# A change to a kernel

A Trainium2 kernel in raw Bass. Each change is traced through the code before it is run; then its result is given, and at the end why.

## The inputs

The reference program's inputs, by name, type and shape:

~~~text
x: float32 [16, 256, 512]
ctx_2048: float32 [16, 256, 512]
L0_xattn_ssm_kernel: float32 [32, 512]
L0_xattn_D: float32 [32]
L0_ffn_router_w: float32 [512, 8]
L0_ffn_Wa: float32 [8, 512, 128]
L0_ffn_Wb: float32 [8, 128, 512]
~~~

## The kernel

This version passes the check below. Parts that the changes do not touch are left out, as marked.

~~~python
from contextlib import ExitStack
import concourse.bass as bass
from concourse import mybir
F32 = mybir.dt.float32
F32R = mybir.dt.float32r
ALU = mybir.AluOpType
ACT = mybir.ActivationFunctionType
AX_X = mybir.AxisListType.X
P = 128
B = 16
HD = 8
H = 32
L = 512
NB = L // P
HALF = 2
BH = B // HALF
CH = HD * BH
REC = 36 * BH
D4 = 3 * CH
D0 = D4 + CH // 2
QREC = REC + 3 * BH
CREC = CH + 3 * BH
NREC = NB * HALF
G = 4
NG = H // G
HEADS = 2
E = 8
RANK = 128
EPS = 1e-5
HUGE = 3.0e38
PAD = P + L
PARTS = [(0, 0), (0, 1), (1, 0)]
TH = HEADS * P
USES = E + HEADS
FRONT = [[], [], [("T", 0)], [("T", 1)], [], [("L", 0)], [("R", 0)], []]
BACK = [[("S", 0), ("S", 1)], [("S", 2), ("S", 3)], [("S", 4), ("S", 5)], [("S", 6), ("S", 7)],
        [("O", (0, 0))], [("O", (0, 1))], [("O", (1, 0))], [("O", (1, 1))]]
def head(g, s):
    return g * G + s
def loads(g, s, ring):
    return g * (G // ring) + s // ring + 1
def before(g, s, n):
    return isinstance(g, int) and head(g, s) < n
def exists(g, s):
    return not isinstance(g, int) or 0 <= head(g, s) < H
def half_no(g, j):
    return HEADS * g + j
def half_exists(g, j):
    return not isinstance(g, int) or 0 <= half_no(g, j) < H // HEADS
def half_before(g, j, n):
    return isinstance(g, int) and half_no(g, j) < n
def tile(j, i):
    return (HEADS * j + i) % G
def expert_steps(g, s, r):
    j, p = s // HEADS, s % HEADS * NB + r
    back = [(what, j - 2, n) for what, n in BACK[p]] if half_exists(g, j - 2) else []
    front = [(what, j - 1, n) for what, n in FRONT[p]] if half_exists(g, j - 1) else []
    return back + front
SUMS = 9
ROUTE = 19
def build(nc, x_t, c_t, taps, skip, w_r, w_a, w_b, consts, out_t):
    padded = [nc.dram_tensor(f"padded_taps_{part}", [H, PAD], F32, kind="Internal").ap() for part in ("high", "low")]
    combine = nc.dram_tensor("combine_weights", [E, TH], F32, kind="Internal").ap()
    with ExitStack() as ctx:
        def sb(name, shape, dt=F32):
            return ctx.enter_context(nc.sbuf_tensor(name, shape, dt))
        def parts(name, shape):
            high = sb(name + "_high", shape, F32R)
            place = nc.sbuf_base
            low = sb(name + "_low", shape, F32R)
            return (high, low), nc.alloc_sbuf_tensor_at(name, shape, F32, offset=place)
        def sem(name):
            return ctx.enter_context(nc.semaphore(name))
        def bank(name):
            return ctx.enter_context(nc.psum_tensor(name, [P, 512], F32))
# ... lines 76 to 78 left out
        wa, wa_f = parts("wa", [P, NB, E, RANK])
# ... lines 80 to 84 left out
        toep = [sb(f"toep{k}", [P, 2, L], F32R) for k in range(2)]
# ... lines 86 to 102 left out
        rlen = sb("rlen", [P, G])
        xn = sb("xn", [P, L])
        junk = xn
        xn_t = [sb(f"xn_t{k}", [P, 2, NB, TH], F32R) for k in range(2)]
        res = sb("res", [P, G, L])
        lg = sb("lg", [P, 6, HEADS, E])
        red = sb("red", [P, 6, HEADS])
        ex = sb("ex", [P, HEADS, E])
        comb = sb("comb", [P, HEADS, E])
        comb_t = sb("comb_t", [E, TH])
        cw = sb("cw", [P, E, TH])
        hs, hw = parts("hidden", [P, E, TH])
        y_ps = [[bank(f"y{i}{f}") for f in range(HALF)] for i in range(2)]
        t_ps = bank("t_ps")
        m_ps = bank("m_ps")
        e_ps = [bank("e0"), bank("e1")]
# ... lines 119 to 124 left out
        s_t = [sem(f"toep_loaded{i}") for i in range(2)]
# ... lines 126 to 136 left out
        s_res, s_xn, s_xT, s_xev = sem("residual_kept"), sem("xn_ready"), sem("xn_transposed"), sem("xn_high")
        s_xlo = sem("xn_low")
        s_lg, s_rt, s_ex = sem("logits"), sem("routing_steps"), sem("exp_done")
        s_cT, s_cS, s_cD = sem("combine_transposed"), sem("combine_in_sbuf"), sem("combine_written")
        s_cw = [sem(f"combine_spread{k}") for k in range(2)]
        s_hh, s_hl = sem("hidden_high"), sem("hidden_low")
        s_e, s_eu = sem("expert_done"), sem("expert_used")
        s_out = [sem(f"stored{i}") for i in range(G)]
        weights = [(wr[:, :, 0], wr[:, :, 1], wr_f[:])] + [[k[:, c] for k in (*wa, wa_f)] for c in range(NB)]
        weights += [[k[:, n:n + 2] for k in (*wb, wb_f)] for n in range(0, E, 2)]
        WEIGHTS = [(0, 1, 2), (3, 4), (5, 6), (7, 8)]
        block = ctx.enter_context(nc.Block())
        def run(eng, group):
            group(0)
            group(1)
            with eng.Fori(2, NG - 1) as g:
                group(g)
            group(NG - 1)
            group(NG)
        @block.sync
        def _(sp):
            def load_x(g, s):
                if not before(g, s, G):
                    sp.wait_ge(s_res, head(g, s) - G + 1)
                    sp.wait_ge(s_xn, head(g, s) - G + 1)
                sp.dma_start(x_in[:, s % G, :], x_t[head(g, s)]).then_inc(s_x[s % G], 16)
            def load_c(g, s):
                if not before(g, s, 2):
                    sp.wait_ge(s_prod, head(g, s) - 1)
                sp.dma_start(c_in[:, s % 2], c_t[head(g, s)].rearrange("p (n c) -> p n c", n=NREC))\
                    .then_inc(s_c[s % 2], 16)
            def load_toeplitz(g, s):
                if not before(g, s, 2):
                    sp.wait_ge(s_y, NB * (head(g, s) - 1))
                for k in range(2):
                    sp.dma_start(toep[k][:, s % 2, :].bitcast(F32), bass.AP(padded[k].tensor, head(g, s) * PAD + 1, [[1, P], [1, L]]))\
                        .then_inc(s_t[s % 2], 16)
            sp.dma_start(kp[:, P:PAD], taps).then_inc(s_taps, 16)
            sp.dma_start(skips[:], skip).then_inc(s_taps, 16)
            load_c(0, 0)
            load_x(0, 0)
            sp.dma_start(cst[:], consts).then_inc(s_const, 16)
            load_x(0, 1)
            load_c(0, 1)
            sp.wait_ge(s_padd, 3)
            for k in range(2):
                sp.dma_start(padded[k], kpp[k].bitcast(F32)).then_inc(s_padw, 16)
            sp.dma_start(wr_f[:], w_r.rearrange("(c p) e -> p c e", p=P)).then_inc(s_load[0], 16)
            sp.wait_ge(s_padw, 32)
            load_toeplitz(0, 0)
            for c in range(NB):
                sp.dma_start(wa_f[:, c], w_a[:, c * P:(c + 1) * P, :].rearrange("e p n -> p e n"))\
                    .then_inc(s_load[1 + c], 16)
            for n in range(E // 2):
                part = slice(2 * n, 2 * n + 2)
                sp.dma_start(wb_f[:, part], w_b[part].rearrange("e p n -> p e n"))\
                    .then_inc(s_load[1 + NB + n], 16)
            def group(g):
                for s in range(G):
                    j = s // HEADS
                    if exists(g, s + 1):
                        load_toeplitz(g, s + 1)
                    if exists(g, s + 2):
                        load_c(g, s + 2)
                    if s % HEADS == 0 and half_exists(g, j - 3):
                        store(g, j - 3, 1)
                    if exists(g, s + 2):
                        load_x(g, s + 2)
                    if s % HEADS == 1 and half_exists(g, j - 2):
                        store(g, j - 2, 0)
                    if s % HEADS == 1 and half_exists(g, j - 1):
                        spread_combine(g, j - 1)
            def spread_combine(g, j):
                u = half_no(g, j)
                sp.wait_ge(s_cS, u + 1)
                sp.dma_start(combine, comb_t[:]).then_inc(s_cD, 16)
                sp.wait_ge(s_cD, 16 * (u + 1))
                for k in range(2):
                    part = slice(k * E // 2, (k + 1) * E // 2)
                    sp.dma_start(cw[:, part].rearrange("p e t -> p (e t)"),
                                 bass.AP(combine.tensor, k * E // 2 * TH, [[0, P], [1, E // 2 * TH]])).then_inc(s_cw[k], 16)
            def store(g, j, i):
                k = tile(j, i)
                sp.wait_ge(s_eu, USES * half_no(g, j) + E + i + 1)
                sp.dma_start(out_t[head(g, HEADS * j + i)], res[:, k, :]).then_inc(s_out[k], 16)
            run(sp, group)
            store(NG, -1, 1)
            for i in range(G):
                sp.wait_ge(s_out[i], 16 * NG)
        @block.gpsimd
        def _(pool):
            def power(out, base, done):
                nc.gpsimd.tensor_tensor(out, base, minus_half[:, 0:1], ALU.pow).then_inc(done, 1)
            def shift(out, nmean, rstd, done):
                nc.gpsimd.tensor_tensor(out, nmean, rstd, ALU.mult).then_inc(done, 1)
            def prep(g, s):
                h, k = head(g, s), s % 2
                pool.wait_ge(s_c[k], 16 * loads(g, s, 2))
                if not before(g, s, 1):
                    pool.wait_ge(s_cd, h)
                if not before(g, s, 2):
                    pool.wait_ge(s_y, NB * (h - 1))
                elif s == 1:
                    pool.wait_ge(s_padw, 32)
                c = c_in[:, k]
                sum2, sum4, sum8 = (prod[:, k, :, D0 + lo:D0 + hi] for lo, hi in ((0, 32), (32, 48), (48, 56)))
                nc.gpsimd.tensor_tensor(sum2, c[:, :, 0:32], c[:, :, 32:64], ALU.add).then_inc(s_cs, 1)
                pool.wait_ge(s_cs, 3 * h + 1)
                nc.gpsimd.tensor_tensor(sum4, sum2[:, :, 0:16], sum2[:, :, 16:32], ALU.add).then_inc(s_cs, 1)
                pool.wait_ge(s_cs, 3 * h + 2)
                nc.gpsimd.tensor_tensor(sum8, sum4[:, :, 0:8], sum4[:, :, 8:16], ALU.add).then_inc(s_cs, 1)
                pool.wait_ge(s_cs, 3 * h + 3)
                nc.gpsimd.tensor_tensor(csum[:], sum8, half[:], ALU.mult).then_inc(s_csum, 1)
                pool.wait_ge(s_csum, h + 1)
                nc.gpsimd.tensor_tensor(
                    prod[:, k, :, D0:REC].rearrange("p n (k b) -> p n k b", b=BH),
                    c[:, :, 0:CH].rearrange("p n (k b) -> p n k b", b=BH),
                    csum[:].unsqueeze(2).to_broadcast([P, NREC, HD, BH]), ALU.subtract).then_inc(s_cd, 1)
                pool.wait_ge(s_ve1, h + 1)
                power(rstd1[:, k:k + 1], ve1[:, k:k + 1], s_rstd1)
                pool.wait_ge(s_rstd1, h + 1)
                shift(shift1[:, k:k + 1], nmean1[:, k:k + 1], rstd1[:, k:k + 1], s_sh1)
            def q_sums(g, s):
                pool.wait_ge(s_qev, 2 * head(g, s) + 2)
                q = qs[:, s % 2]
                for d in (1, 2, 3):
                    nc.gpsimd.tensor_tensor(q[:, :, (d - 1) * CH:d * CH], q[:, :, D0:D0 + CH],
                                            q[:, :, D0 + d * BH:D0 + d * BH + CH], ALU.add).then_inc(s_qs, 1)
                nc.gpsimd.tensor_tensor(q[:, :, D4:D0], q[:, :, D0:D0 + 32], q[:, :, D0 + 32:D0 + 64], ALU.add)\
                    .then_inc(s_qs, 1)
            def lengths(g, s):
                h, i = head(g, s), s % G
                pool.wait_ge(s_ve2, h + 1)
                power(rstd2[:, i:i + 1], ve2[:, i:i + 1], s_rs2)
                pool.wait_ge(s_rs2, h + 1)
                shift(shift2[:, i:i + 1], nmean2[:, i:i + 1], rstd2[:, i:i + 1], s_sh2)
                pool.wait_ge(s_nn, h + 1)
                j = s // HEADS
                if not half_before(g, j, 2):
                    pool.wait_ge(s_rt, ROUTE * (half_no(g, j) - 2) + 2)
                power(rlen[:, i:i + 1], nn2[:, i:i + 1], s_rl)
            def part_sums(g, s):
                h = head(g, s)
                pool.wait_ge(s_wt, NB * (h + 1))
                if not before(g, s, 1):
                    pool.wait_ge(s_att, h)
                nc.gpsimd.tensor_tensor(att[:], w[:, :, CH:2 * CH], w[:, :, 2 * CH:D4], ALU.add).then_inc(s_d23, 1)
            nc.gpsimd.memset(minus_half[:], -0.5).then_inc(s_half, 1)
            nc.gpsimd.memset(half[:], 0.5).then_inc(s_half, 1)
            pool.wait_ge(s_half, 2)
            prep(0, 0)
            q_sums(0, 0)
            def group(g):
                for s in range(G):
                    if exists(g, s + 1):
                        prep(g, s + 1)
                    for k in WEIGHTS[head(g, s - 1)] if before(g, s, len(WEIGHTS) + 1) and head(g, s) else ():
                        pool.wait_ge(s_high, k + 1)
                        high, low, whole = weights[k]
                        nc.gpsimd.tensor_tensor(low, whole, high.bitcast(F32), ALU.subtract).then_inc(s_low, 1)
                    if exists(g, s - 1):
                        lengths(g, s - 1)
                    if exists(g, s + 1):
                        q_sums(g, s + 1)
                    if exists(g, s):
                        part_sums(g, s)
            run(pool, group)
        @block.scalar
        def _(act):
            def q_out(g, s):
                h = head(g, s)
                act.wait_ge(s_qT, h + 1)
                if not before(g, s, 2):
                    act.wait_ge(s_wt, NB * (h - 1))
                src = t_ps[:].rearrange("p (n c) -> p n c", n=NREC)
                nc.scalar.copy(qs[:, s % 2, :, D0:D0 + CH], src).then_inc(s_qev, 1)
                nc.scalar.copy(qs[:, s % 2, :, REC:QREC], src[:, :, 0:3 * BH]).then_inc(s_qev, 1)
            def moments(row, h, k, total, nmean, dev, steps, done):
                nc.scalar.activation(junk[:], row, ACT.Copy, accum_out=total[:, k:k + 1]).then_inc(steps, 1)
                act.wait_ge(steps, 2 * h + 1)
                nc.scalar.mul(nmean[:, k:k + 1], total[:, k:k + 1], -1.0 / L).then_inc(steps, 1)
                act.wait_ge(steps, 2 * h + 2)
                nc.scalar.activation(junk[:], row, ACT.Square, bias=nmean[:, k:k + 1], accum_out=dev[:, k:k + 1])\
                    .then_inc(done, 1)
            def moments1(g, s):
                h, k = head(g, s), s % 2
                act.wait_ge(s_x[s % G], 16 * loads(g, s, G))
                if not before(g, s, 2):
                    act.wait_ge(s_qn, h - 1)
                if not before(g, s, 3):
                    act.wait_ge(s_dev2, h - 2)
                elif h:
                    act.wait_ge(s_dev1, h)
                moments(x_in[:, s % G, :], h, k, total1, nmean1, dev1, s_mo1, s_dev1)
            def moments2(g, s):
                h, i = head(g, s), s % G
                act.wait_ge(s_x2, h + 1)
                act.wait_ge(s_dev1, min(h + 3, H) if isinstance(g, int) else h + 3)
                moments(x_in[:, i, :], h, i, total2, nmean2, dev2, s_mo2, s_dev2)
            def split_pairs(g, s):
                h, k = head(g, s), s % 2
                act.wait_ge(s_prod, h + 1)
                nc.scalar.copy(pair[0][:, k], prod[:, k]).then_inc(s_ph, 1)
            def norm(out, row, rstd, shift, done):
                nc.scalar.activation(out, row, ACT.Identity, bias=shift, scale=rstd).then_inc(done, 1)
            def norm_q(g, s):
                h, k = head(g, s), s % 2
                act.wait_ge(s_sh1, h + 1)
                if not before(g, s, 1):
                    act.wait_ge(s_qT, h)
                norm(qn[:], x_in[:, s % G, :], rstd1[:, k:k + 1], shift1[:, k:k + 1], s_qn)
            def norm_x(g, j, i):
                k, n = tile(j, i), half_no(g, j) * HEADS + i
                act.wait_ge(s_sh2, n + 1)
                if i == 0:
                    act.wait_ge(s_dev2, n + 2)
                if not (half_before(g, j, 1) and i == 0):
                    act.wait_ge(s_xT, n)
                norm(xn[:], x_in[:, k, :], rstd2[:, k:k + 1], shift2[:, k:k + 1], s_xn)
            def keep(g, j, i):
                k, n = tile(j, i), head(g, HEADS * j + i)
                act.wait_ge(s_x2, n + 1)
                if not half_before(g, j, 2):
                    act.wait_ge(s_out[k], 16 * (g + j // 2))
                nc.scalar.copy(res[:, k, :], x_in[:, k, :]).then_inc(s_res, 1)
            def xn_out(g, j, i):
                act.wait_ge(s_xT, half_no(g, j) * HEADS + i + 1)
                if not half_before(g, j, 2):
                    act.wait_ge(s_e, USES * (half_no(g, j) - 2) + E)
                nc.scalar.copy(xn_t[0][:, j % 2, :, i * P:(i + 1) * P], m_ps[:].rearrange("p (c t) -> p c t", c=NB))\
                    .then_inc(s_xev, 1)
            def exponentials(g, j):
                act.wait_ge(s_rt, ROUTE * half_no(g, j) + 5)
                nc.scalar.activation(ex[:], lg[:, 1], ACT.Exp).then_inc(s_ex, 1)
            def combine_out(g, j):
                act.wait_ge(s_cT, half_no(g, j) + 1)
                if not half_before(g, j, 1):
                    act.wait_ge(s_cD, 16 * half_no(g, j))
                nc.scalar.copy(comb_t[:], m_ps[0:E, 0:TH]).then_inc(s_cS, 1)
            def hidden_high(g, j, e):
                act.wait_ge(s_eu, USES * half_no(g, j) + e + 2)
                nc.scalar.copy(hs[0][:, e:e + 2, :], hw[:, e:e + 2, :]).then_inc(s_hh, 1)
            def front(step, g, s, *n):
                if half_exists(g, s // HEADS - 1):
                    step(g, s // HEADS - 1, *n)
            def back(step, g, s, *n):
                if half_exists(g, s // HEADS - 2):
                    step(g, s // HEADS - 2, *n)
            def split_weights(g, s):
                for k in WEIGHTS[head(g, s)] if before(g, s, len(WEIGHTS)) else ():
                    act.wait_ge(s_load[k], 16)
                    nc.scalar.copy(weights[k][0], weights[k][2]).then_inc(s_high, 1)
            def even_head(g, s):
                if exists(g, s + 1):
                    moments1(g, s + 1)
                front(keep, g, s, 0)
                if exists(g, s + 1):
                    norm_q(g, s + 1)
                back(hidden_high, g, s, 0)
                if exists(g, s - 1):
                    moments2(g, s - 1)
                front(norm_x, g, s, 0)
                if exists(g, s + 1):
                    q_out(g, s + 1)
                back(hidden_high, g, s, 2)
                if exists(g, s + 1):
                    split_pairs(g, s + 1)
                front(xn_out, g, s, 0)
                front(norm_x, g, s, 1)
                back(hidden_high, g, s, 4)
                front(xn_out, g, s, 1)
                split_weights(g, s)
# ... lines 409 to 423 left out
            def group(g):
                for s in range(G):
                    (odd_head if s % HEADS else even_head)(g, s)
# ... lines 427 to 432 left out
        def _(pe):
            def transpose_blocks(out, block_of, done):
                for n in range(NB):
                    turned = pe.matmul(out[:, n * P:(n + 1) * P], block_of(n), ident, start=(n == 0),
                                       stop=(n == NB - 1), is_transpose=True, skip_group_check=True)
                turned.then_inc(done, 1)
            def turn_q(g, s):
                h = head(g, s)
                pe.wait_ge(s_qn, h + 1)
                if not before(g, s, 2):
                    pe.wait_ge(s_x2, h - 1)
                transpose_blocks(t_ps, lambda n: qn[:, n * P:(n + 1) * P], s_qT)
            def convolve(g, s, r):
                h = head(g, s)
                if r == 0:
                    pe.wait_ge(s_t[s % 2], 32 * loads(g, s, 2))
                    pe.wait_ge(s_pair, h + 1)
                if not (before(g, s, 1) and r < 2):
                    pe.wait_ge(s_wt, NB * h + r - 1)
                for f in range(HALF):
                    for n in range(r + 1):
                        for a, b in PARTS:
                            product = pe.matmul(y_ps[r % 2][f][:, 0:REC], toep[a][:, s % 2, (r - n) * P:(r - n + 1) * P],
                                                pair[b][:, s % 2, n * HALF + f, :], start=(n == 0 and (a, b) == PARTS[0]),
                                                stop=(n == r and (a, b) == PARTS[-1]))
                product.then_inc(s_y, 1)
            def turn_attention(g, s):
                h = head(g, s)
                pe.wait_ge(s_sum, SUMS * (h + 1))
                pe.wait_ge(s_qev, 2 * min(h + 2, H) if isinstance(g, int) else 2 * (h + 2))
                transpose_blocks(t_ps, lambda n: att[:, n * HALF:(n + 1) * HALF, :], s_att)
            def turn_x(g, j, i):
                n = half_no(g, j) * HEADS + i
                pe.wait_ge(s_xn, n + 1)
                if i > 0:
                    pe.wait_ge(s_xlo, n)
                elif not half_before(g, j, 1):
                    pe.wait_ge(s_cS, half_no(g, j))
                transpose_blocks(m_ps, lambda b: xn[:, b * P:(b + 1) * P], s_xT)
            def logits(g, j):
                pe.wait_ge(s_xlo, HEADS * (half_no(g, j) + 1))
                if half_before(g, j, 1):
                    pe.wait_ge(s_low, 1)
                for i in range(HEADS):
                    for n in range(NB):
                        for a in range(2):
                            product = pe.matmul(m_ps[:, 2 * i * E:(2 * i + 2 - a) * E], xn_t[a][:, j % 2, n, i * P:(i + 1) * P],
                                                wr[:, n, 0:2 - a, :], start=(i == 0 and n == 0 and a == 0),
                                                stop=(i == HEADS - 1 and n == NB - 1 and a == 1), skip_group_check=True)
                product.then_inc(s_lg, 1)
            def turn_combine(u):
                pe.wait_ge(s_rt, ROUTE * (u + 1))
                for i in range(HEADS):
                    turned = pe.matmul(m_ps[0:E, i * P:(i + 1) * P], comb[:, i, :], ident, start=(i == 0),
                                       stop=(i == HEADS - 1), is_transpose=True, skip_group_check=True)
                turned.then_inc(s_cT, 1)
            def expert_bank(g, j, use):
                if use >= 2 or not half_before(g, j, 1):
                    pe.wait_ge(s_eu, USES * half_no(g, j) + use - 1)
            def hidden(g, j, e):
                if e == 0 and half_before(g, j, 1):
                    pe.wait_ge(s_low, 1 + NB)
                expert_bank(g, j, e)
                for c in range(NB):
                    for a, b in PARTS:
                        product = pe.matmul(e_ps[e % 2][:, 0:TH], wa[a][:, c, e, :], xn_t[b][:, j % 2, c, :],
                                            start=(c == 0 and (a, b) == PARTS[0]), stop=(c == NB - 1 and (a, b) == PARTS[-1]))
                product.then_inc(s_e, 1)
            def outputs(g, j, i, part):
                if part == 0:
                    expert_bank(g, j, E + i)
                if i == 0 and half_before(g, j, 1):
                    pe.wait_ge(s_low, len(weights))
                if i == 0:
                    pe.wait_ge(s_hl, E // 2 * half_no(g, j) + E // 4 * (part + 1))
                experts = range(part * E // 2, (part + 1) * E // 2)
                for e in experts:
                    for a, b in PARTS:
                        product = pe.matmul(e_ps[i][:], hs[a][:, e, i * P:(i + 1) * P], wb[b][:, e, :],
                                            start=(e == 0 and (a, b) == PARTS[0]), stop=(e == E - 1 and (a, b) == PARTS[-1]))
                if part == 1:
                    product.then_inc(s_e, 1)
            def experts(g, s, r):
                for what, j, n in expert_steps(g, s, r):
                    if what == "T":
                        turn_x(g, j, n)
                    if what == "L":
                        logits(g, j)
                    if what == "R":
                        turn_combine(half_no(g, j))
                    if what == "S":
                        hidden(g, j, n)
                    if what == "O":
                        outputs(g, j, *n)
            def group(g):
                for s in range(G):
                    for r in range(NB):
                        if exists(g, s):
                            convolve(g, s, r)
                        if r == 1 and exists(g, s - 1):
                            turn_attention(g, s - 1)
                        if r == 2 and exists(g, s + 1):
                            turn_q(g, s + 1)
                        experts(g, s, r)
            pe.wait_ge(s_const, 16)
            turn_q(0, 0)
            run(pe, group)
        @block.vector
        def _(dve):
            def var_eps(h, k, dev, ve, s_dev, s_ve):
                dve.wait_ge(s_dev, h + 1)
                nc.vector.tensor_scalar(ve[:, k:k + 1], dev[:, k:k + 1], 1.0 / L, EPS, ALU.mult, ALU.add).then_inc(s_ve, 1)
            def products_1(g, s):
                if before(g, s, 2) and s == 1:
                    dve.wait_ge(s_padw, 32)
                dve.wait_ge(s_c[s % 2], 16 * loads(g, s, 2))
                product(s, 1)
                product(s, 2)
            def product(s, d):
                c = c_in[:, s % 2]
                nc.vector.tensor_tensor(prod[:, s % 2, :, (d - 1) * CH:d * CH], c[:, :, 0:CH],
                                        c[:, :, d * BH:d * BH + CH], ALU.mult)
            def products_2(g, s):
                c, p = c_in[:, s % 2], prod[:, s % 2]
                product(s, 3)
                nc.vector.tensor_tensor(p[:, :, D4:D0], c[:, :, 0:32], c[:, :, 32:64], ALU.mult)
            def products_3(g, s):
                h = head(g, s)
                c, p = c_in[:, s % 2], prod[:, s % 2]
                dve.wait_ge(s_cd, h + 1)
                nc.vector.scalar_tensor_tensor(p[:, :, D0:REC], p[:, :, D0:REC], 2.0, c[:, :, 0:CH], ALU.mult, ALU.mult)\
                    .then_inc(s_prod, 1)
            def split_pairs(g, s):
                h, k = head(g, s), s % 2
                dve.wait_ge(s_ph, h + 1)
                nc.vector.tensor_tensor(pair[1][:, k], prod[:, k], pair[0][:, k].bitcast(F32), ALU.subtract)\
                    .then_inc(s_pair, 1)
            def weigh(g, s, r):
                h = head(g, s)
                dve.wait_ge(s_y, NB * h + r + 1)
                if r == 0:
                    dve.wait_ge(s_qs, NB * (h + 1))
                    if not before(g, s, 1):
                        dve.wait_ge(s_sum, SUMS * h)
                for f in range(HALF):
                    n = r * HALF + f
                    weighted = nc.vector.tensor_tensor(w[:, n, :], y_ps[r % 2][f][:, 0:REC], qs[:, s % 2, n, 0:REC], ALU.mult)
                weighted.then_inc(s_wt, 1)
            def sum_pairs(g, s, part):
# ... lines 582 to 585 left out
                def add(out, in0, in1, after):
                    if after:
                        dve.wait_ge(s_sum, first + after)
                    nc.vector.tensor_tensor(out, in0, in1, ALU.add).then_inc(s_sum, 1)
                if part == 0:
                    dve.wait_ge(s_wt, NB * (h + 1))
                    add(a, a, w[:, :, 0:CH], 0)
                    add(a2, a2, w[:, :, D4:D0].unsqueeze(2).to_broadcast([P, NREC, 2, CH // 2]), 1)
                if part == 1:
                    dve.wait_ge(s_d23, h + 1)
                    add(a, a, att[:], 2)
                for d in {0: (), 1: (1,), 2: (2, 3)}[part]:
# ... lines 598 to 601 left out
            def residual(g, s):
                h, i = head(g, s), s % G
                dve.wait_ge(s_att, h + 1)
                nc.vector.tensor_tensor(x_in[:, i, :], t_ps[:], x_in[:, i, :], ALU.add).then_inc(s_x2, 1)
            def lengths(g, s):
                h, i = head(g, s), s % G
                dve.wait_ge(s_rs2, h + 1)
                nc.vector.scalar_tensor_tensor(nn[:, i:i + 1], rstd2[:, i:i + 1], rstd2[:, i:i + 1], dev2[:, i:i + 1],
                                               ALU.mult, ALU.mult).then_inc(s_nn0, 1)
                dve.wait_ge(s_nn0, h + 1)
                nc.vector.tensor_scalar(nn2[:, i:i + 1], nn[:, i:i + 1], 1e-24, None, ALU.max).then_inc(s_nn, 1)
            def xn_low(g, j, i):
                dve.wait_ge(s_xev, HEADS * half_no(g, j) + i + 1)
                cols = slice(i * P, (i + 1) * P)
                nc.vector.tensor_tensor(xn_t[1][:, j % 2, :, cols], m_ps[:].rearrange("p (c t) -> p c t", c=NB),
                                        xn_t[0][:, j % 2, :, cols].bitcast(F32), ALU.subtract).then_inc(s_xlo, 1)
            def scale_logits(g, j):
                u, k = half_no(g, j), tile(j, 0)
                dve.wait_ge(s_lg, u + 1)
                dve.wait_ge(s_rl, HEADS * (u + 1))
                for part in range(2):
                    nc.vector.tensor_tensor(lg[:, 4 + part], m_ps[:, 0:2 * HEADS * E].rearrange("p (i k e) -> p i k e", i=HEADS, e=E)[:, :, part],
                                            rlen[:, k:k + HEADS].unsqueeze(2).to_broadcast([P, HEADS, E]), ALU.mult)\
                        .then_inc(s_rt, 1)
            def route(g, j):
                scale_logits(g, j)
                u = half_no(g, j)
                first = ROUTE * u
                done = [2]
                wide = lambda a: a.unsqueeze(2).to_broadcast([P, HEADS, E])
                lower = preference.unsqueeze(1).to_broadcast([P, HEADS, E])
                def step(ins):
                    done[0] += 1
                    ins.then_inc(s_rt, 1)
                    dve.wait_ge(s_rt, first + done[0])
                dve.wait_ge(s_rt, first + 2)
                step(nc.vector.tensor_tensor(lg[:, 0], lg[:, 4], lg[:, 5], ALU.add))
                step(nc.vector.tensor_reduce(red[:, 0], lg[:, 0], AX_X, ALU.max))
                step(nc.vector.tensor_tensor(lg[:, 1], lg[:, 0], wide(red[:, 0]), ALU.subtract))
                step(nc.vector.scalar_tensor_tensor(lg[:, 2], lg[:, 1], 0.0, lower, ALU.is_ge, ALU.mult))
                step(nc.vector.tensor_reduce(red[:, 1], lg[:, 2], AX_X, ALU.max))
                step(nc.vector.tensor_tensor(lg[:, 3], lg[:, 2], wide(red[:, 1]), ALU.is_equal))
                step(nc.vector.scalar_tensor_tensor(lg[:, 4], lg[:, 3], -HUGE, lg[:, 1], ALU.mult, ALU.add))
                step(nc.vector.tensor_reduce(red[:, 2], lg[:, 4], AX_X, ALU.max))
                step(nc.vector.tensor_tensor(lg[:, 5], lg[:, 4], wide(red[:, 2]), ALU.is_equal))
                step(nc.vector.tensor_tensor(lg[:, 2], lg[:, 5], lower, ALU.mult))
                step(nc.vector.tensor_reduce(red[:, 3], lg[:, 2], AX_X, ALU.max))
                step(nc.vector.tensor_tensor(lg[:, 4], lg[:, 2], wide(red[:, 3]), ALU.is_equal))
                step(nc.vector.tensor_tensor(lg[:, 0], lg[:, 3], lg[:, 4], ALU.add))
                dve.wait_ge(s_ex, u + 1)
                step(nc.vector.tensor_tensor(lg[:, 5], ex[:], lg[:, 0], ALU.mult))
                step(nc.vector.reduce_sum(red[:, 4], lg[:, 5], AX_X))
                step(nc.vector.reciprocal(red[:, 5], red[:, 4]))
                step(nc.vector.tensor_tensor(comb[:], lg[:, 5], wide(red[:, 5]), ALU.mult))
            def weigh_hidden(g, j, e):
                u = half_no(g, j)
                dve.wait_ge(s_e, USES * u + e + 1)
                dve.wait_ge(s_cw[e // (E // 2)], 16 * (u + 1))
                nc.vector.tensor_tensor(hw[:, e, :], e_ps[e % 2][:, 0:TH], cw[:, e, :], ALU.mult)\
                    .then_inc(s_eu, 1)
            def finish(g, j, i):
                k = tile(j, i)
                dve.wait_ge(s_e, USES * half_no(g, j) + E + i + 1)
                dve.wait_ge(s_res, head(g, HEADS * j + i) + 1)
                nc.vector.tensor_tensor(res[:, k, :], e_ps[i][:], res[:, k, :], ALU.add).then_inc(s_eu, 1)
            nc.vector.memset(kp[:, 0:P], 0.0)
            dve.wait_ge(s_taps, 32)
            nc.vector.tensor_tensor(kp[:, P:P + 1], kp[:, P:P + 1], skips[:], ALU.add).then_inc(s_padd, 1)
            dve.wait_ge(s_padd, 1)
            nc.vector.tensor_copy(kpp[0], kp).then_inc(s_padd, 1)
            dve.wait_ge(s_padd, 2)
            nc.vector.tensor_tensor(kpp[1], kp, kpp[0].bitcast(F32), ALU.subtract).then_inc(s_padd, 1)
            var_eps(0, 0, dev1, ve1, s_dev1, s_ve1)
            products_1(0, 0)
            products_2(0, 0)
            products_3(0, 0)
            split_pairs(0, 0)
            def hidden_low(g, j, e):
                dve.wait_ge(s_hh, E // 2 * half_no(g, j) + e // 2 + 1)
                nc.vector.tensor_tensor(hs[1][:, e:e + 2, :], hw[:, e:e + 2, :],
                                        hs[0][:, e:e + 2, :].bitcast(F32), ALU.subtract).then_inc(s_hl, 1)
            def front(step, g, s, *n):
                if half_exists(g, s // HEADS - 1):
                    step(g, s // HEADS - 1, *n)
            def back(step, g, s, *n):
                if half_exists(g, s // HEADS - 2):
                    step(g, s // HEADS - 2, *n)
            def even_head(g, s):
                this, following, preceding = exists(g, s), exists(g, s + 1), exists(g, s - 1)
                if following:
                    var_eps(head(g, s + 1), (s + 1) % 2, dev1, ve1, s_dev1, s_ve1)
                if preceding:
                    sum_pairs(g, s - 1, 2)
                if this:
                    weigh(g, s, 0)
                back(weigh_hidden, g, s, 0)
                back(weigh_hidden, g, s, 1)
                if following:
                    products_1(g, s + 1)
                if preceding:
                    residual(g, s - 1)
                back(hidden_low, g, s, 0)
                back(weigh_hidden, g, s, 2)
                if this:
                    weigh(g, s, 1)
                back(weigh_hidden, g, s, 3)
                if following:
                    products_2(g, s + 1)
                if preceding:
                    var_eps(head(g, s - 1), (s - 1) % G, dev2, ve2, s_dev2, s_ve2)
                if following:
                    products_3(g, s + 1)
                if preceding:
                    lengths(g, s - 1)
                if this:
                    weigh(g, s, 2)
                back(hidden_low, g, s, 2)
                back(weigh_hidden, g, s, 4)
                if following:
                    split_pairs(g, s + 1)
                back(weigh_hidden, g, s, 5)
                front(xn_low, g, s, 0)
                back(hidden_low, g, s, 4)
                if this:
                    weigh(g, s, 3)
                back(weigh_hidden, g, s, 6)
                if this:
                    sum_pairs(g, s, 0)
                back(weigh_hidden, g, s, 7)
                if this:
                    sum_pairs(g, s, 1)
                front(xn_low, g, s, 1)
# ... lines 734 to 768 left out
            def group(g):
                for s in range(G):
                    (odd_head if s % HEADS else even_head)(g, s)
            run(dve, group)
def kernel(x, ctx_2048, L0_xattn_ssm_kernel, L0_xattn_D, L0_ffn_router_w, L0_ffn_Wa, L0_ffn_Wb):
# ... lines 774 to 779 left out
    consts = np.concatenate([np.eye(P, dtype=np.float32),
                             np.tile(np.arange(E, 0, -1, dtype=np.float32), (P, 1))], axis=1)
# ... lines 782 to 786 left out
    for name, a in ins.items():
        a = np.ascontiguousarray(a)
        arrays[f"in_{name}_dram"] = a
        args.append(nc.dram_tensor(f"in_{name}_dram", a.shape, mybir.dt.from_np(a.dtype), kind="ExternalInput").ap())
    args.append(nc.dram_tensor("out_dram", [H, P, L], F32, kind="ExternalOutput").ap())
# ... lines 792 to 796 left out
~~~

## The check

Each version is built for the chip and then run in the instruction-level simulator with its race detector on. The run must end, and the outputs must be finite and agree with the reference within bounds. A version can fail by a data race, a semaphore race, a deadlock, NaN or inf, wrong values, a read of memory that it has not written, or a refusal by the build. The simulator fills memory that was never written with NaN and refuses most reads of bytes that still belong to an earlier tile.

## Change 1, to the kernel above

~~~diff
--- before.py
+++ after.py
@@ -30,7 +30,7 @@
 HUGE = 3.0e38
 PAD = P + L
 PARTS = [(0, 0), (0, 1), (1, 0)]
-TH = HEADS * P
+ROWS = HEADS * P
 USES = E + HEADS
 FRONT = [[], [], [("T", 0)], [("T", 1)], [], [("L", 0)], [("R", 0)], []]
 BACK = [[("S", 0), ("S", 1)], [("S", 2), ("S", 3)], [("S", 4), ("S", 5)], [("S", 6), ("S", 7)],
@@ -43,24 +43,24 @@
     return isinstance(g, int) and head(g, s) < n
 def exists(g, s):
     return not isinstance(g, int) or 0 <= head(g, s) < H
-def half_no(g, j):
+def duo_no(g, j):
     return HEADS * g + j
-def half_exists(g, j):
-    return not isinstance(g, int) or 0 <= half_no(g, j) < H // HEADS
-def half_before(g, j, n):
-    return isinstance(g, int) and half_no(g, j) < n
+def duo_exists(g, j):
+    return not isinstance(g, int) or 0 <= duo_no(g, j) < H // HEADS
+def duo_before(g, j, n):
+    return isinstance(g, int) and duo_no(g, j) < n
 def tile(j, i):
     return (HEADS * j + i) % G
 def expert_steps(g, s, r):
     j, p = s // HEADS, s % HEADS * NB + r
-    back = [(what, j - 2, n) for what, n in BACK[p]] if half_exists(g, j - 2) else []
-    front = [(what, j - 1, n) for what, n in FRONT[p]] if half_exists(g, j - 1) else []
+    back = [(what, j - 2, n) for what, n in BACK[p]] if duo_exists(g, j - 2) else []
+    front = [(what, j - 1, n) for what, n in FRONT[p]] if duo_exists(g, j - 1) else []
     return back + front
 SUMS = 9
 ROUTE = 19
 def build(nc, x_t, c_t, taps, skip, w_r, w_a, w_b, consts, out_t):
     padded = [nc.dram_tensor(f"padded_taps_{part}", [H, PAD], F32, kind="Internal").ap() for part in ("high", "low")]
-    combine = nc.dram_tensor("combine_weights", [E, TH], F32, kind="Internal").ap()
+    combine = nc.dram_tensor("combine_weights", [E, ROWS], F32, kind="Internal").ap()
     with ExitStack() as ctx:
         def sb(name, shape, dt=F32):
             return ctx.enter_context(nc.sbuf_tensor(name, shape, dt))
@@ -103,15 +103,15 @@
         rlen = sb("rlen", [P, G])
         xn = sb("xn", [P, L])
         junk = xn
-        xn_t = [sb(f"xn_t{k}", [P, 2, NB, TH], F32R) for k in range(2)]
+        xn_t = [sb(f"xn_t{k}", [P, 2, NB, ROWS], F32R) for k in range(2)]
         res = sb("res", [P, G, L])
         lg = sb("lg", [P, 6, HEADS, E])
         red = sb("red", [P, 6, HEADS])
         ex = sb("ex", [P, HEADS, E])
         comb = sb("comb", [P, HEADS, E])
-        comb_t = sb("comb_t", [E, TH])
-        cw = sb("cw", [P, E, TH])
-        hs, hw = parts("hidden", [P, E, TH])
+        comb_t = sb("comb_t", [E, ROWS])
+        cw = sb("cw", [P, E, ROWS])
+        hs, hw = parts("hidden", [P, E, ROWS])
         y_ps = [[bank(f"y{i}{f}") for f in range(HALF)] for i in range(2)]
         t_ps = bank("t_ps")
         m_ps = bank("m_ps")
@@ -144,7 +144,7 @@
         s_out = [sem(f"stored{i}") for i in range(G)]
         weights = [(wr[:, :, 0], wr[:, :, 1], wr_f[:])] + [[k[:, c] for k in (*wa, wa_f)] for c in range(NB)]
         weights += [[k[:, n:n + 2] for k in (*wb, wb_f)] for n in range(0, E, 2)]
-        WEIGHTS = [(0, 1, 2), (3, 4), (5, 6), (7, 8)]
+        split_beside = [(0, 1, 2), (3, 4), (5, 6), (7, 8)]
         block = ctx.enter_context(nc.Block())
         def run(eng, group):
             group(0)
@@ -169,8 +169,8 @@
                 if not before(g, s, 2):
                     sp.wait_ge(s_y, NB * (head(g, s) - 1))
                 for k in range(2):
-                    sp.dma_start(toep[k][:, s % 2, :].bitcast(F32), bass.AP(padded[k].tensor, head(g, s) * PAD + 1, [[1, P], [1, L]]))\
-                        .then_inc(s_t[s % 2], 16)
+                    sp.dma_start(toep[k][:, s % 2, :].bitcast(F32),
+                                 bass.AP(padded[k].tensor, head(g, s) * PAD + 1, [[1, P], [1, L]])).then_inc(s_t[s % 2], 16)
             sp.dma_start(kp[:, P:PAD], taps).then_inc(s_taps, 16)
             sp.dma_start(skips[:], skip).then_inc(s_taps, 16)
             load_c(0, 0)
@@ -198,26 +198,26 @@
                         load_toeplitz(g, s + 1)
                     if exists(g, s + 2):
                         load_c(g, s + 2)
-                    if s % HEADS == 0 and half_exists(g, j - 3):
+                    if s % HEADS == 0 and duo_exists(g, j - 3):
                         store(g, j - 3, 1)
                     if exists(g, s + 2):
                         load_x(g, s + 2)
-                    if s % HEADS == 1 and half_exists(g, j - 2):
+                    if s % HEADS == 1 and duo_exists(g, j - 2):
                         store(g, j - 2, 0)
-                    if s % HEADS == 1 and half_exists(g, j - 1):
+                    if s % HEADS == 1 and duo_exists(g, j - 1):
                         spread_combine(g, j - 1)
             def spread_combine(g, j):
-                u = half_no(g, j)
+                u = duo_no(g, j)
                 sp.wait_ge(s_cS, u + 1)
                 sp.dma_start(combine, comb_t[:]).then_inc(s_cD, 16)
                 sp.wait_ge(s_cD, 16 * (u + 1))
                 for k in range(2):
                     part = slice(k * E // 2, (k + 1) * E // 2)
                     sp.dma_start(cw[:, part].rearrange("p e t -> p (e t)"),
-                                 bass.AP(combine.tensor, k * E // 2 * TH, [[0, P], [1, E // 2 * TH]])).then_inc(s_cw[k], 16)
+                                 bass.AP(combine.tensor, k * E // 2 * ROWS, [[0, P], [1, E // 2 * ROWS]])).then_inc(s_cw[k], 16)
             def store(g, j, i):
                 k = tile(j, i)
-                sp.wait_ge(s_eu, USES * half_no(g, j) + E + i + 1)
+                sp.wait_ge(s_eu, USES * duo_no(g, j) + E + i + 1)
                 sp.dma_start(out_t[head(g, HEADS * j + i)], res[:, k, :]).then_inc(s_out[k], 16)
             run(sp, group)
             store(NG, -1, 1)
@@ -272,8 +272,8 @@
                 shift(shift2[:, i:i + 1], nmean2[:, i:i + 1], rstd2[:, i:i + 1], s_sh2)
                 pool.wait_ge(s_nn, h + 1)
                 j = s // HEADS
-                if not half_before(g, j, 2):
-                    pool.wait_ge(s_rt, ROUTE * (half_no(g, j) - 2) + 2)
+                if not duo_before(g, j, 2):
+                    pool.wait_ge(s_rt, ROUTE * (duo_no(g, j) - 2) + 2)
                 power(rlen[:, i:i + 1], nn2[:, i:i + 1], s_rl)
             def part_sums(g, s):
                 h = head(g, s)
@@ -290,7 +290,7 @@
                 for s in range(G):
                     if exists(g, s + 1):
                         prep(g, s + 1)
-                    for k in WEIGHTS[head(g, s - 1)] if before(g, s, len(WEIGHTS) + 1) and head(g, s) else ():
+                    for k in split_beside[s - 1] if before(g, s, len(split_beside) + 1) and s else ():
                         pool.wait_ge(s_high, k + 1)
                         high, low, whole = weights[k]
                         nc.gpsimd.tensor_tensor(low, whole, high.bitcast(F32), ALU.subtract).then_inc(s_low, 1)
@@ -346,44 +346,44 @@
                     act.wait_ge(s_qT, h)
                 norm(qn[:], x_in[:, s % G, :], rstd1[:, k:k + 1], shift1[:, k:k + 1], s_qn)
             def norm_x(g, j, i):
-                k, n = tile(j, i), half_no(g, j) * HEADS + i
+                k, n = tile(j, i), duo_no(g, j) * HEADS + i
                 act.wait_ge(s_sh2, n + 1)
                 if i == 0:
                     act.wait_ge(s_dev2, n + 2)
-                if not (half_before(g, j, 1) and i == 0):
+                if not (duo_before(g, j, 1) and i == 0):
                     act.wait_ge(s_xT, n)
                 norm(xn[:], x_in[:, k, :], rstd2[:, k:k + 1], shift2[:, k:k + 1], s_xn)
             def keep(g, j, i):
                 k, n = tile(j, i), head(g, HEADS * j + i)
                 act.wait_ge(s_x2, n + 1)
-                if not half_before(g, j, 2):
+                if not duo_before(g, j, 2):
                     act.wait_ge(s_out[k], 16 * (g + j // 2))
                 nc.scalar.copy(res[:, k, :], x_in[:, k, :]).then_inc(s_res, 1)
             def xn_out(g, j, i):
-                act.wait_ge(s_xT, half_no(g, j) * HEADS + i + 1)
-                if not half_before(g, j, 2):
-                    act.wait_ge(s_e, USES * (half_no(g, j) - 2) + E)
+                act.wait_ge(s_xT, duo_no(g, j) * HEADS + i + 1)
+                if not duo_before(g, j, 2):
+                    act.wait_ge(s_e, USES * (duo_no(g, j) - 2) + E)
                 nc.scalar.copy(xn_t[0][:, j % 2, :, i * P:(i + 1) * P], m_ps[:].rearrange("p (c t) -> p c t", c=NB))\
                     .then_inc(s_xev, 1)
             def exponentials(g, j):
-                act.wait_ge(s_rt, ROUTE * half_no(g, j) + 5)
+                act.wait_ge(s_rt, ROUTE * duo_no(g, j) + 5)
                 nc.scalar.activation(ex[:], lg[:, 1], ACT.Exp).then_inc(s_ex, 1)
             def combine_out(g, j):
-                act.wait_ge(s_cT, half_no(g, j) + 1)
-                if not half_before(g, j, 1):
-                    act.wait_ge(s_cD, 16 * half_no(g, j))
-                nc.scalar.copy(comb_t[:], m_ps[0:E, 0:TH]).then_inc(s_cS, 1)
+                act.wait_ge(s_cT, duo_no(g, j) + 1)
+                if not duo_before(g, j, 1):
+                    act.wait_ge(s_cD, 16 * duo_no(g, j))
+                nc.scalar.copy(comb_t[:], m_ps[0:E, 0:ROWS]).then_inc(s_cS, 1)
             def hidden_high(g, j, e):
-                act.wait_ge(s_eu, USES * half_no(g, j) + e + 2)
+                act.wait_ge(s_eu, USES * duo_no(g, j) + e + 2)
                 nc.scalar.copy(hs[0][:, e:e + 2, :], hw[:, e:e + 2, :]).then_inc(s_hh, 1)
             def front(step, g, s, *n):
-                if half_exists(g, s // HEADS - 1):
+                if duo_exists(g, s // HEADS - 1):
                     step(g, s // HEADS - 1, *n)
             def back(step, g, s, *n):
-                if half_exists(g, s // HEADS - 2):
+                if duo_exists(g, s // HEADS - 2):
                     step(g, s // HEADS - 2, *n)
             def split_weights(g, s):
-                for k in WEIGHTS[head(g, s)] if before(g, s, len(WEIGHTS)) else ():
+                for k in split_beside[head(g, s)] if before(g, s, len(split_beside)) else ():
                     act.wait_ge(s_load[k], 16)
                     nc.scalar.copy(weights[k][0], weights[k][2]).then_inc(s_high, 1)
             def even_head(g, s):
@@ -462,16 +462,16 @@
                 pe.wait_ge(s_qev, 2 * min(h + 2, H) if isinstance(g, int) else 2 * (h + 2))
                 transpose_blocks(t_ps, lambda n: att[:, n * HALF:(n + 1) * HALF, :], s_att)
             def turn_x(g, j, i):
-                n = half_no(g, j) * HEADS + i
+                n = duo_no(g, j) * HEADS + i
                 pe.wait_ge(s_xn, n + 1)
                 if i > 0:
                     pe.wait_ge(s_xlo, n)
-                elif not half_before(g, j, 1):
-                    pe.wait_ge(s_cS, half_no(g, j))
+                elif not duo_before(g, j, 1):
+                    pe.wait_ge(s_cS, duo_no(g, j))
                 transpose_blocks(m_ps, lambda b: xn[:, b * P:(b + 1) * P], s_xT)
             def logits(g, j):
-                pe.wait_ge(s_xlo, HEADS * (half_no(g, j) + 1))
-                if half_before(g, j, 1):
+                pe.wait_ge(s_xlo, HEADS * (duo_no(g, j) + 1))
+                if duo_before(g, j, 1):
                     pe.wait_ge(s_low, 1)
                 for i in range(HEADS):
                     for n in range(NB):
@@ -487,24 +487,24 @@
                                        stop=(i == HEADS - 1), is_transpose=True, skip_group_check=True)
                 turned.then_inc(s_cT, 1)
             def expert_bank(g, j, use):
-                if use >= 2 or not half_before(g, j, 1):
-                    pe.wait_ge(s_eu, USES * half_no(g, j) + use - 1)
+                if use >= 2 or not duo_before(g, j, 1):
+                    pe.wait_ge(s_eu, USES * duo_no(g, j) + use - 1)
             def hidden(g, j, e):
-                if e == 0 and half_before(g, j, 1):
+                if e == 0 and duo_before(g, j, 1):
                     pe.wait_ge(s_low, 1 + NB)
                 expert_bank(g, j, e)
                 for c in range(NB):
                     for a, b in PARTS:
-                        product = pe.matmul(e_ps[e % 2][:, 0:TH], wa[a][:, c, e, :], xn_t[b][:, j % 2, c, :],
+                        product = pe.matmul(e_ps[e % 2][:, 0:ROWS], wa[a][:, c, e, :], xn_t[b][:, j % 2, c, :],
                                             start=(c == 0 and (a, b) == PARTS[0]), stop=(c == NB - 1 and (a, b) == PARTS[-1]))
                 product.then_inc(s_e, 1)
             def outputs(g, j, i, part):
                 if part == 0:
                     expert_bank(g, j, E + i)
-                if i == 0 and half_before(g, j, 1):
+                if i == 0 and duo_before(g, j, 1):
                     pe.wait_ge(s_low, len(weights))
                 if i == 0:
-                    pe.wait_ge(s_hl, E // 2 * half_no(g, j) + E // 4 * (part + 1))
+                    pe.wait_ge(s_hl, E // 2 * duo_no(g, j) + E // 4 * (part + 1))
                 experts = range(part * E // 2, (part + 1) * E // 2)
                 for e in experts:
                     for a, b in PARTS:
@@ -519,7 +519,7 @@
                     if what == "L":
                         logits(g, j)
                     if what == "R":
-                        turn_combine(half_no(g, j))
+                        turn_combine(duo_no(g, j))
                     if what == "S":
                         hidden(g, j, n)
                     if what == "O":
@@ -611,12 +611,12 @@
                 dve.wait_ge(s_nn0, h + 1)
                 nc.vector.tensor_scalar(nn2[:, i:i + 1], nn[:, i:i + 1], 1e-24, None, ALU.max).then_inc(s_nn, 1)
             def xn_low(g, j, i):
-                dve.wait_ge(s_xev, HEADS * half_no(g, j) + i + 1)
+                dve.wait_ge(s_xev, HEADS * duo_no(g, j) + i + 1)
                 cols = slice(i * P, (i + 1) * P)
                 nc.vector.tensor_tensor(xn_t[1][:, j % 2, :, cols], m_ps[:].rearrange("p (c t) -> p c t", c=NB),
                                         xn_t[0][:, j % 2, :, cols].bitcast(F32), ALU.subtract).then_inc(s_xlo, 1)
             def scale_logits(g, j):
-                u, k = half_no(g, j), tile(j, 0)
+                u, k = duo_no(g, j), tile(j, 0)
                 dve.wait_ge(s_lg, u + 1)
                 dve.wait_ge(s_rl, HEADS * (u + 1))
                 for part in range(2):
@@ -625,7 +625,7 @@
                         .then_inc(s_rt, 1)
             def route(g, j):
                 scale_logits(g, j)
-                u = half_no(g, j)
+                u = duo_no(g, j)
                 first = ROUTE * u
                 done = [2]
                 wide = lambda a: a.unsqueeze(2).to_broadcast([P, HEADS, E])
@@ -654,14 +654,14 @@
                 step(nc.vector.reciprocal(red[:, 5], red[:, 4]))
                 step(nc.vector.tensor_tensor(comb[:], lg[:, 5], wide(red[:, 5]), ALU.mult))
             def weigh_hidden(g, j, e):
-                u = half_no(g, j)
+                u = duo_no(g, j)
                 dve.wait_ge(s_e, USES * u + e + 1)
                 dve.wait_ge(s_cw[e // (E // 2)], 16 * (u + 1))
-                nc.vector.tensor_tensor(hw[:, e, :], e_ps[e % 2][:, 0:TH], cw[:, e, :], ALU.mult)\
+                nc.vector.tensor_tensor(hw[:, e, :], e_ps[e % 2][:, 0:ROWS], cw[:, e, :], ALU.mult)\
                     .then_inc(s_eu, 1)
             def finish(g, j, i):
                 k = tile(j, i)
-                dve.wait_ge(s_e, USES * half_no(g, j) + E + i + 1)
+                dve.wait_ge(s_e, USES * duo_no(g, j) + E + i + 1)
                 dve.wait_ge(s_res, head(g, HEADS * j + i) + 1)
                 nc.vector.tensor_tensor(res[:, k, :], e_ps[i][:], res[:, k, :], ALU.add).then_inc(s_eu, 1)
             nc.vector.memset(kp[:, 0:P], 0.0)
@@ -677,14 +677,14 @@
             products_3(0, 0)
             split_pairs(0, 0)
             def hidden_low(g, j, e):
-                dve.wait_ge(s_hh, E // 2 * half_no(g, j) + e // 2 + 1)
+                dve.wait_ge(s_hh, E // 2 * duo_no(g, j) + e // 2 + 1)
                 nc.vector.tensor_tensor(hs[1][:, e:e + 2, :], hw[:, e:e + 2, :],
                                         hs[0][:, e:e + 2, :].bitcast(F32), ALU.subtract).then_inc(s_hl, 1)
             def front(step, g, s, *n):
-                if half_exists(g, s // HEADS - 1):
+                if duo_exists(g, s // HEADS - 1):
                     step(g, s // HEADS - 1, *n)
             def back(step, g, s, *n):
-                if half_exists(g, s // HEADS - 2):
+                if duo_exists(g, s // HEADS - 2):
                     step(g, s // HEADS - 2, *n)
             def even_head(g, s):
                 this, following, preceding = exists(g, s), exists(g, s + 1), exists(g, s - 1)
~~~

### Trace

1. The hunks in order.
 - Constants: `TH` becomes `ROWS`, still `HEADS * P` = 256.
 - Helpers: `half_no`, `half_exists`, `half_before` become `duo_no`, `duo_exists`, `duo_before`, with the same bodies. `expert_steps` follows.
 - DRAM tensor `combine` and SBUF tensors `xn_t`, `comb_t`, `cw`, `hs`/`hw` take `ROWS` in their shapes.
 - `WEIGHTS` becomes `split_beside`, same tuples.
 - `load_toeplitz`: the line break inside the `dma_start` moves; it concerns `toep`, `padded`, `s_t`.
 - Sync `group`, `spread_combine`, `store`: names only, on `s_cS`, `s_cD`, `s_cw`, `s_eu`, `s_out`.
 - Pool `lengths`: names only, on `s_rt`.
 - Pool `group`: the condition and index of the low-part loop change from `WEIGHTS[head(g, s - 1)] ... and head(g, s)` to `split_beside[s - 1] ... and s`; it concerns `s_high`, `s_low`, the low weight parts.
 - Scalar helpers: names only, `split_weights` keeping `head(g, s)` as its index.
 - Tensor helpers: names only, on `m_ps`, `e_ps`, `s_low`, `s_hl`, `s_e`.
 - Vector helpers: names only.

2. Sizes. `ROWS` = 2 * 128 = 256, as before. `xn_t` is [128, 2, 4, 256], `cw` [128, 8, 256], `comb_t` [8, 256], and the DRAM step in `bass.AP(combine.tensor, k * E // 2 * ROWS, ...)` is k * 1024. No byte moves, so no space sum changes. Closed.

3. Names. Does a printed line still use an old name? `weigh_hidden`, `hidden`, `combine_out` and `spread_combine` all take `ROWS`. The printed lines of all five engines use the `duo_` names. The lines left out (odd_head, sum_pairs and others) cannot be checked for old names; no judgement rests on them.

4. `load_toeplitz`. Destination `toep[k][:, s % 2, :].bitcast(F32)`, source offset `head(g, s) * PAD + 1`, pattern `[[1, P], [1, L]]`, increment 16 on `s_t[s % 2]`, twice per head. Tensor waits `32 * loads(g, s, 2)`. Only the place of the line break differs. Closed.

5. Scalar high parts. `split_weights` runs `for k in split_beside[head(g, s)] if before(g, s, len(split_beside))`. At heads 0, 1, 2, 3 that gives k = 0-2, 3-4, 5-6, 7-8. The even heads' call is printed; whether the odd heads' call exists lies in the left-out odd_head, which the diff leaves alone. The intended total on `s_high` is 9.

6. Pool low parts, the one changed expression. Does it visit the same trips? `before(g, s, len(split_beside) + 1)` is true for an int g with 4 * g + s < 5.
 - g = 0, s = 0: head 0. Old: `head(g, s)` is 0, nothing. New: s is 0, nothing.
 - g = 0, s = 1: old `WEIGHTS[0]`, new `split_beside[0]` = (0, 1, 2). `s_low` reaches 3.
 - g = 0, s = 2: both index 1, (3, 4). `s_low` reaches 5.
 - g = 0, s = 3: both index 2, (5, 6). `s_low` reaches 7.
 - g = 1, s = 0: head 4 < 5. Old: `head(1, 0)` = 4 is true, and `head(1, -1)` = 3 gives (7, 8). New: s is 0, which is false, so the tuple is `()`. Nothing is issued.
 - g = 1, s = 1: head 5, `before` is false in both.
 - g inside `Fori`: not an int, `before` is false. g = NG - 1 = 7 and g = 8: heads 28 and up, false.
 So the new version issues the subtraction for k = 0 to 6 only. Entries 7 and 8 are `weights[7]` and `weights[8]`, the `wb` parts for experts 4-5 and 6-7. Their low parts are never written.

7. Does another line raise `s_low` to 9? In the printed code `.then_inc(s_low, 1)` stands once, in this pool loop. In the passing version that loop gives 3 + 2 + 2 + 2 = 9 increments, exactly `len(weights)` = 1 + 4 + 4 = 9, so the passing code needs no second source. Were a hidden line to add more, the count would have exceeded 9; nothing printed suggests it. The new total is 7.

8. Who waits on it? `logits` at duo 0 waits for 1: met. `hidden` at e = 0 of duo 0 waits for `1 + NB` = 5: met by 7. `outputs`: `if i == 0 and duo_before(g, j, 1): pe.wait_ge(s_low, len(weights))` waits for 9. Is that reached? `expert_steps(g, s, r)` with g = 1, s = 1, r = 0: j = 0, p = 4, `BACK[4]` = `("O", (0, 0))`, back with j - 2 = -2, `duo_exists(1, -2)`: 2 - 2 = 0, in range. So `outputs(1, -2, 0, 0)` is issued; `duo_before(1, -2, 1)` is 0 < 1, true. The tensor engine waits for `s_low` >= 9 with 7 as the final value.

9. Consequence. The tensor queue stops in head 5, after `convolve(1, 1, 0)`. No later convolution is issued, so `s_y` stays below what vector's next `weigh` asks. Vector, scalar and pool stop in turn, as does sync on `s_res` in `load_x`. The pool cannot reach another low-part trip, since none exists beyond g = 1. The block therefore cannot end.

10. Could something else be met sooner? The missing low parts of `wb[1]` for experts 4 to 7 are read only in `outputs` part 1, behind the same blocked wait, so that unwritten read is not reached. The pool's remaining `s_high` waits go to 7 at most and are met by the same scalar copies as before. Removing the two pool instructions also removes their waits for `s_high` 8 and 9; neighbours `prep(1, 1)` and `lengths(1, -1)` carry waits of their own on `s_c`, `s_cd`, `s_y`, `s_ve2` and `s_nn`, and neither touches the weights. No new race appears before head 5.

11. Weighing. The renames and the line break leave the behaviour as it was. The changed truth test drops the trip g = 1, s = 0, leaves `s_low` at 7 and makes the wait for 9 in `outputs` unsatisfiable on every schedule. The forecast is a hang in the tensor engine at head 5, ahead of any read of the unwritten `wb` low parts.

Verdict before the run: it deadlocks (chance of passing: 2 in 100).

### Result

The version deadlocked.

~~~text
DeadlockException: Deadlock detected!
simulate(): machine quiescent with 16 timeline(s) still parked — deadlock:
  The program has branches, so an instruction said to be still to come may never run.
  Core 0: PE is stuck at I-2346 (EventSemaphore, just before
~~~

## Trying a fix

Steps 6 and 8 of the trace found this fault: PE, parked at I-2346 on an EventSemaphore, fits the wait for `s_low` >= 9 in `outputs`, with 7 as the final count. The message is cut before the semaphore's name, so that match is likely, not read. The repair must restore the trip at head 4.

~~~diff
--- before.py
+++ after.py
@@ -291,5 +291,5 @@
                     if exists(g, s + 1):
                         prep(g, s + 1)
-                    for k in split_beside[s - 1] if before(g, s, len(split_beside) + 1) and s else ():
+                    for k in split_beside[head(g, s - 1)] if before(g, s, len(split_beside) + 1) and head(g, s) else ():
                         pool.wait_ge(s_high, k + 1)
                         high, low, whole = weights[k]
~~~

With `head(g, s)` as the test and `head(g, s - 1)` as the index, g = 1, s = 0 selects (7, 8) again, so `s_low` reaches 3 + 2 + 2 + 2 = 9 and the wait in `outputs` is met. Head 0 still issues nothing, and inside `Fori` the test `before` is false before any index is taken. All else is renaming and a moved line break; the remaining risk is an old name in a left-out line, which the build would already have refused. Chance of passing: 98 in 100.

The patched version passed the check.

The run confirms that the restored expression ends the deadlock and exposes no second fault; the patched version was not run on a chip. The patch cures the fault, adds no order beyond the passing kernel's, and gives up only the change's shorter index and test; the renames stay. The run did not test its two halves apart: by the code, `head(g, s)` as the test alone would do, since `split_beside[-1]` is also (7, 8).

## Why change 1 failed

The deciding rule, that a wait whose count is never reached blocks its queue on every schedule, comes from the code, and the Trainium skill's page on debugging hangs lists unsatisfiable semaphore waits as a cause. Before the change, the global `head(g, s)` protected these lines: it is nonzero at the first trip of the second group, where the position `s` is 0. A chip would hang as well; not run.

The trace in hindsight. The forecast was right. Step 6 decided it by running the changed test at g = 1, s = 0, and step 8 found the waiter. Step 5 left the odd heads' `split_weights` call open because `odd_head` is left out, and step 7 inferred from the passing total that no hidden line raises `s_low`; the pass of the patched version, which changes only this loop, supports the first, and the deadlock set beside that pass supports the second. Step 3's doubt about old names in left-out lines is settled by the build having gone through to the simulator. The low parts named in step 10 are written in the patched version.

To carry over. When a rename also replaces a global index such as `head(g, s)` by the position `s` within a group, run the loop at the first trip of the second group and compare the producer's final count with the consumer's wait.
